# A change to a kernel

A Trainium2 kernel in raw Bass. Each change is traced through the code before it is run; then its result is given, and at the end why.

## The inputs

From the reference program:

~~~python
kernel_name = 'mk_xattn_ffn_d1_seqx_r2_1e09b0'
~~~

The reference program's inputs, by name, type and shape:

~~~text
x: float32 [32, 512, 512]
ctx_1024: float32 [32, 512, 512]
L0_xattn_igate_w: float32 [8, 1536]
L0_xattn_igate_b: float32 [8]
L0_xattn_fgate_w: float32 [8, 1536]
L0_xattn_fgate_b: float32 [8]
L0_xattn_out_w: float32 [512]
L0_ffn_attn_mask: bool [2048, 2048]
L0_ffn_Wg: float32 [512, 16]
L0_ffn_Wq: float32 [16, 512, 64]
L0_ffn_bq: float32 [16, 64]
L0_ffn_Wkv: float32 [16, 512, 128]
L0_ffn_bkv: float32 [16, 128]
L0_ffn_Wo: float32 [16, 64, 512]
L0_ffn_bo: float32 [512]
L0_ffn_ln_g: float32 [512]
L0_ffn_ln_b: float32 [512]
~~~

## The kernel

This version passes the check below. Parts that the changes do not touch are left out, as marked.

~~~python
from contextlib import ExitStack
import concourse.bass as bass
from concourse import mybir
ALU = mybir.AluOpType
ACT = mybir.ActivationFunctionType
AX = mybir.AxisListType
F32 = mybir.dt.float32
BF16 = mybir.dt.bfloat16
P = 128
MASKED = -1.0e30
LOWEST = -3.0e38
LN_EPS = 1e-5
# ... lines 13 to 35 left out
    base = 3 * G - (G + 3) // 4
# ... lines 37 to 39 left out
def after(eng, sem, value):
    if value > 0:
        eng.wait_ge(sem, value)
def recurrence_stage(nc, scope, nb, args, x1_dram, keep):
    x, ctx, consts, gate_w, gate_b, out_w, wg = args
    logits_all, rstd_all = keep
    S, E = x.shape[1:]
    NC, KC, NH = S // P, E // P, 8
    DH = E // NH
    V = DH + 1
    NE = logits_all.shape[2]
# ... lines 51 to 54 left out
    XR, CR, TR, HR, VR, NR = 20, 14, 9, 3, 3, 4
    steps = range(-AHEAD, CHUNKS + BEHIND)
    order = Rings(steps, CHUNKS)
    def sb(name, shape, dt=F32):
        return scope.enter_context(nc.sbuf_tensor("rec_" + name, shape, dt))
    def psum(name):
        return scope.enter_context(nc.psum_tensor("rec_" + name, [P, 4 * P], F32))
    def sem(name):
        return scope.enter_context(nc.semaphore("rec_" + name))
# ... lines 64 to 80 left out
    ident = sb("ident", [P, P])
    triu = sb("triu", [P, P])
    ones = sb("ones", [P, P])
# ... lines 84 to 115 left out
    rows = [sb(f"rows{p}", [P, S], BF16) for p in range(2)]
# ... lines 117 to 131 left out
    o_ps = [psum(f"o_ps{e}") for e in range(2)]
# ... lines 133 to 135 left out
    x_in = [sem(f"x_in{i}") for i in range(8)]
    c_in = [sem(f"c_in{i}") for i in range(8)]
    x1_st = [sem(f"x1_st{i}") for i in range(4)]
    const_in, setup, link_s, mean_set, means = sem("const_in"), sem("setup"), sem("setup_link"), sem("mean_set"), sem("means")
    pool_set = sem("pool_set")
# ... lines 141 to 146 left out
    part0, rest0, part1, rin_done = sem("part0"), sem("rest0"), sem("part1"), sem("rin_done")
# ... lines 148 to 150 left out
    o_full, o_read, u_full, st_done = sem("o_full"), sem("o_read"), sem("u_full"), sem("st_done")
# ... lines 152 to 166 left out
        for dst, src in ((ident[:], consts[0]), (triu[:], consts[1]), (ones[:], consts[2]), (gw_in[:], gate_w),
                         (gbias[:], gate_b), (w8[:], out_w), (wr[:], wg),
                         (kt[:].rearrange("p t k s -> p (t k s)")[:, 0:16 * P], consts[4:20].rearrange("n p f -> p n f")),
                         (qt[:].rearrange("p t k s -> p (t k s)")[:, 0:5 * P], consts[20:25].rearrange("n p f -> p n f"))):
# ... lines 171 to 286 left out
    def _(pe):
# ... lines 288 to 308 left out
        def gate_group(key):
# ... lines 310 to 327 left out
            elif kind == "g_rows":
                small(pe, sm_read, ("cumsum", n))
                for c in range(NC):
                    mm = nc.tensor.transpose(sm_ps[0:NH, c * P:(c + 1) * P], gm[:, 0, c, :], ident[:])
            elif kind == "m_columns":
# ... lines 333 to 335 left out
                mm = nc.tensor.matmul(sm_ps[:, NC * NH:2 * NC * NH], ones[0:NH, :], mend[:].rearrange("p c h -> p (c h)"),
                                      start=True, stop=True)
            elif kind == "rows":
                pe.wait_ge(rin_done, n + 1)
                o = sm_ps[0:64, 0:256].bitcast(BF16)
                for c in range(NC):
                    mm = nc.tensor.transpose(o[:, c * P:(c + 1) * P], rin[:, c].rearrange("p a b h -> p (a b h)"),
                                             ident_bf[:])
            elif kind == "router":
                pe.wait_ge(tp_read, order.transposed["x1", NC * n + NC - 1])
                for k in range(KC):
                    for c in range(NC):
                        mm = nc.tensor.matmul(sm_ps[32 * c:32 * c + 32, 0:P], wrc[:, k, :], yt[:, c, k, :],
                                              start=(k == 0), stop=(k == KC - 1))
            elif kind == "logits":
                mm = nc.tensor.transpose(sm_ps[:, 0:P], lsb[:], ident[:])
            mm.then_inc(sm_full, 1)
        def scores(g):
# ... lines 354 to 356 left out
            for k in range(KC):
                for e in range(2):
                    r = slice(DH * e, DH * (e + 1))
                    mm = nc.tensor.matmul(s_ps[e][:, k * P:(k + 1) * P], kt[r, t, k, :], qt[r, t, k, :],
                                          start=True, stop=True)
            mm.then_inc(s_full, 1)
        def log_inter(G):
# ... lines 364 to 367 left out
            for k in range(KC):
                o = l_ps[:, k * P:(k + 1) * P]
                nc.tensor.matmul(o, sel_q[:, 0, k, :], src[:, c * P:(c + 1) * P], start=(k == 0), stop=False)
                mm = nc.tensor.matmul(o, sel_q[:, 1, k, :], src[:, c * P - 1:c * P].broadcast_to([P, P]),
                                      start=False, stop=(k == KC - 1))
            mm.then_inc(l_full, 1)
        def log_decay(G, e):
# ... lines 375 to 377 left out
            cols = rows[n % 2][:, c * P:(c + 1) * P]
            nc.tensor.matmul(l_ps[:], ident_bf[:], mask_bf[:].rearrange("p k s -> p (k s)"), start=True, stop=False)
            nc.tensor.matmul(l_ps[:], cols, sel_g[:, e].rearrange("p k s -> p (k s)"), start=False, stop=False)
            for k in range(KC):
                mm = nc.tensor.matmul(l_ps[:, k * P:(k + 1) * P], sel_m[:, e, k, :], cols, start=False, stop=(k == KC - 1))
            mm.then_inc(l_full, 1)
        def products(g):
# ... lines 385 to 396 left out
            for e in range(2):
                pe.wait_ge(c_done, 2 * g + e + 1)
                for k in range(KC):
                    for s in range(0, P, DH):
                        mm = nc.tensor.matmul(o_ps[e][s:s + DH, k * V:(k + 1) * V], cmat[e][:, k, s:s + DH],
# ... lines 402 to 404 left out
        def updates(g):
            pe.wait_ge(kw_done, outer(g))
            after(pe, st_done, outer(g) - 1)
            for k in range(KC):
                for e in range(2):
                    h = 2 * k + e
                    mm = nc.tensor.matmul(u_ps[DH * e:DH * (e + 1), k * V:(k + 1) * V], kw[:, outer(g) % 2, h, :],
# ... lines 412 to 444 left out
    def _(act):
# ... lines 446 to 448 left out
        def put(dst, kind, G, scale=1.0):
# ... lines 450 to 470 left out
        def decay(g):
            after(act, st_done, outer(g - 1))
            act.wait_ge(l_read, log_at(g, "inter"))
            for k in range(KC):
                ins = nc.scalar.activation(decayed[:, k, :], state[:, k, :], ACT.Copy, scale=em[g % 2][:, k, P - 1:P])
# ... lines 476 to 519 left out
        def normalise(G):
# ... lines 521 to 523 left out
            nc.scalar.activation(xh[:, G % HR, :], xr[:, G % XR, :], ACT.Identity, bias=xrn[:, G % 4, 1:2],
                                 scale=xrn[:, G % 4, 0:1]).then_inc(x_hat, 1)
# ... lines 526 to 577 left out
    def _(dve):
        vec = nc.vector
        k = [0]
        def link(ins):
            k[0] += 1
            ins.then_inc(link_s, 1)
            dve.wait_ge(link_s, k[0])
        raw = kt[:].rearrange("p t k s -> p (t k s)")
        more = qt[:].rearrange("p t k s -> p (t k s)")
# ... lines 587 to 610 left out
        def weigh(g, e):
# ... lines 612 to 615 left out
            vec.tensor_tensor(cmat[e][:].rearrange("p k s -> p (k s)"), s_ps[e][:],
                              dmat[e][:].rearrange("p k s -> p (k s)"), ALU.mult).then_inc(c_done, 1)
        def inter_queries(G):
            dve.wait_ge(l_read, log_at(G, "inter"))
            if G >= 2:
                dve.wait_ge(o_full, G - 1)
            vec.tensor_tensor(qe[G % 2][:], qt[:, G % TR], em[G % 2][:], ALU.mult).then_inc(qe_done, 1)
        def advance(g):
# ... lines 624 to 628 left out
            else:
                dve.wait_ge(dec_done, 2 * (g // 4) + c)
                vec.tensor_tensor(state[:], decayed[:], up, ALU.add).then_inc(st_done, 1)
# ... lines 632 to 637 left out
        def variances(G):
            dve.wait_ge(sq_done, G + 1)
            after(dve, harg_done, G - 1)
            vec.tensor_reduce(ssum[:, G % 2], sq[:], AX.X, ALU.add).then_inc(ssum_done, 1)
        def head_norm(G):
            dve.wait_ge(hrs_done, G + 1)
            after(dve, x1_done, G - 1)
            vec.tensor_tensor(hn[G % 2][:], num[:, G % NR, :, 0:DH],
                              hrs[:, G % 2].unsqueeze(2).broadcast_to([P, NH, DH]), ALU.mult).then_inc(hn_done, 1)
        def input_moments(G):
            dve.wait_ge(x_in[G % 8], 16 * (G // 8 + 1))
            if G >= 4:
                dve.wait_ge(x_rs, G // 2 - 1)
            vec.bn_stats(xstat[:, G % 2, :], xr[:, G % XR, :]).then_inc(x_link, 1)
# ... lines 652 to 658 left out
        def residual(G):
            x1 = xr[:, G % XR, :]
            dve.wait_ge(hw_done, G + 1)
            vec.tensor_tensor(x1, x1, hn[G % 2][:].rearrange("p h d -> p (h d)"), ALU.add).then_inc(x1_done, 1)
        def token_moments(G):
# ... lines 664 to 666 left out
            vec.bn_stats(ystat[:, G % 2, :], xr[:, G % XR, :]).then_inc(y_link, 1)
            dve.wait_ge(y_link, G + 1)
            vec.bn_aggr(yagg[:, G % (2 * NC), :], ystat[:, G % 2, :]).then_inc(y_var, 1)
        flat = "p c h -> p (c h)"
        def gate_step(key):
# ... lines 672 to 674 left out
            if kind == "gates":
                vec.tensor_scalar(gsb[:], sm_ps[:, 0:P], gbias[:, 0:1], None, ALU.add).then_inc(sm_read, 1)
# ... lines 677 to 679 left out
            elif kind == "cumsum":
                vec.tensor_copy(cums[:].rearrange(flat), sm_ps[:, 0:NC * NH])
                after(dve, rest0, n)
                vec.tensor_tensor(gm[:, 0], gates[p][:, :, 0:NH], sm_ps[:, 0:NC * NH].rearrange("p (c h) -> p c h", c=NC),
                                  ALU.add).then_inc(sm_read, 1)
            elif kind == "g_rows":
# ... lines 686 to 688 left out
                vec.tensor_tensor(mend[:], mrow[:, P - 1::P].unsqueeze(2).broadcast_to([NH, NC, NH]),
                                  ident[0:NH, 0:NH].unsqueeze(1).broadcast_to([NH, NC, NH]), ALU.mult).then_inc(mend_done, 1)
            elif kind == "m_columns":
# ... lines 692 to 694 left out
                vec.tensor_scalar(gm[:, 1], mcol[:, 0], -1.0, None, ALU.mult).then_inc(negm_done, 1)
                vec.tensor_tensor(exarg[:, 0], gm[:, 0], mcol[:, 1], ALU.subtract)
                vec.tensor_tensor(exarg[:, 1], cums[:], mcol[:, 0], ALU.subtract).then_inc(sm_read, 1)
            elif kind == "rows":
                vec.tensor_copy(rows[p][0:64, :], sm_ps[0:64, 0:256].bitcast(BF16)).then_inc(sm_read, 1)
# ... lines 700 to 736 left out
class Shapes:
    def __init__(self, NB, S, E, NE, DH):
        self.NB, self.S, self.E, self.NE, self.DH = NB, S, E, NE, DH
# ... lines 740 to 742 left out
        self.NC = S // P
        self.T = P // self.G
        self.KC = E // P
        assert self.PK == NB and self.TOP == 2 and self.T % 8 == 0
def expert_stage(nc, scope, z, keep, x1_dram, wqkv, bqkv, wo_in, vecs, consts, tables, gather, prepared, vall, att):
# ... lines 748 to 758 stand in the diff
        return scope.enter_context(nc.psum_tensor("exp_" + name, [P, 4 * P], F32))
    def sem(name):
        return scope.enter_context(nc.semaphore("exp_" + name))
    iotab = sb("iotab", [P, NI])
    peak = sb("peak", [P, NB])
    total = sb("total", [P, NB])
    eq = sb("eq", [P, NE, NB])
    left = sb("left", [P, NE, NB])
    m1 = sb("m1", [P, NE])
    first = sb("first", [P, NE])
    second = sb("second", [P, NE])
# ... lines 770 to 777 stand in the diff
    wm = sb("w_means", [P, NE, W3])
    xg = [sb(f"x1_rows{r}", [P, 2, z.E]) for r in range(RING)]
# ... lines 780 to 789 stand in the diff
    mxb = sb("mxb", [K, P])
    tot = sb("tot", [P, K])
    rec = sb("rec", [P, K])
    t_ps = [[psum(f"t_ps{b}{i}") for i in range(2)] for b in range(2)]
    q_ps = [psum(f"q_ps{b}") for b in range(2)]
    m_ps = [psum(f"m_ps{b}") for b in range(2)]
# ... lines 796 to 808 stand in the diff
    x1_rows = x1_dram.rearrange("n s e -> (n s) e")
    @block.sync
    def _(sp):
        def weights(g):
            sp.dma_start(w[:, 4 * g:4 * g + 4], wqkv[:, 4 * g:4 * g + 4]).then_inc(w_in[g], 16)
        weights(0)
        sp.dma_start(iotab[:], consts[26, :, 0:NI]).then_inc(const_in, 16)
        sp.dma_start(ident[:], consts[0]).then_inc(const_in, 16)
        sp.dma_start(tokid[:], consts[25]).then_inc(const_in, 16)
        weights(1)
        sp.dma_start(bias[:], bqkv).then_inc(b_in, 16)
        sp.wait_ge(rows_in[1], 32)
# ... lines 821 to 832 stand in the diff
        def fetch(m):
            c, h = divmod(m, NE)
            if h == 0:
# ... lines 836 to 856 left out
    def _(pe):
        pe.wait_ge(mean_set, 1)
        def weight_means(h):
# ... lines 860 to 862 left out
            for k in range(KC):
                mm = nc.tensor.matmul(m_ps[h % 2][:, 0:W3], mean[:], w[:, h, k, :], start=(k == 0), stop=(k == KC - 1))
            mm.then_inc(mean_full, 1)
        def transposes(m):
# ... lines 867 to 869 left out
            for i in range(2):
                for k in range(KC):
                    mm = nc.tensor.transpose(t_ps[m % 2][i][:, k * P:(k + 1) * P], xg[m % RING][:, i, k * P:(k + 1) * P],
                                             ident[:])
            mm.then_inc(transposed, 1)
        def projections(m):
# ... lines 876 to 879 left out
                pe.wait_ge(q_read, m - 1)
            for i in range(2):
                for k in range(KC):
# ... lines 883 to 893 stand in the diff
        pe.wait_ge(const_in, 48)
        for m in range(UNITS + 1):
            if m < UNITS:
# ... lines 897 to 917 stand in the diff
        pe.wait_ge(max_done, 1)
        nc.tensor.transpose(m_ps[0][0:K, 0:P], mx[:], ident[:]).then_inc(max_full, 1)
        pe.wait_ge(peak_done, 1)
        nc.tensor.matmul(m_ps[1][:, 0:K], mxb[:], ident[0:K, 0:K], start=True, stop=True).then_inc(peak_full, 1)
# ... lines 922 to 925 left out
    def _(act):
# ... lines 927 to 929 left out
        def copy_means(h):
            act.wait_ge(mean_full, h + 1)
            nc.scalar.activation(wm[:, h, :], m_ps[h % 2][:, 0:W3], ACT.Copy).then_inc(mean_read, 1)
        def evict(m):
            act.wait_ge(transposed, m + 1)
            if m >= 2:
                act.wait_ge(q_full, m - 1)
# ... lines 937 to 951 stand in the diff
        for m in range(UNITS):
            c, h = divmod(m, NE)
            evict(m)
            if m + EARLY < NE:
# ... lines 956 to 965 stand in the diff
    def _(dve):
        vec = nc.vector
        n = [0]
        def link(ins):
            n[0] += 1
            ins.then_inc(link_s, 1)
            dve.wait_ge(link_s, n[0])
# ... lines 973 to 979 stand in the diff
            link(vec.tensor_tensor(eq[:], eq[:], iota, ALU.mult))
        def route(c, part):
            probs = probs_all[:, c]
            by_token = probs.rearrange("p h b -> p b h")
            rstd = rstd_all[:, c].unsqueeze(1).broadcast_to(full)
# ... lines 985 to 1011 left out
            elif part == 9:
                link(vec.tensor_reduce(second[:], eq[:], AX.X, ALU.min))
                vec.tensor_tensor(idx[:, c, :, 0], first[:], second[:], ALU.min).then_inc(idx_done, 1)
                vec.tensor_tensor(idx[:, c, :, 1], first[:], second[:], ALU.max).then_inc(idx_done, 1)
# ... lines 1016 to 1030 left out
        def read(m):
# ... lines 1032 to 1035 left out
            for i in range(2):
                rs = rsel[:, c, h, i:i + 1]
                vec.scalar_tensor_tensor(vall[:, c, h, i, :], q_ps[m % 2][:, i * W3 + 2 * DH:(i + 1) * W3], rs,
                                         bias[:, h, 2 * DH:], ALU.mult, ALU.add)
                ins = vec.scalar_tensor_tensor(qk[m % 4][:, i, :], q_ps[m % 2][:, i * W3:i * W3 + 2 * DH], rs,
                                               bias[:, h, 0:2 * DH], ALU.mult, ALU.add)
            ins.then_inc(q_read, 1)
        def logits(m):
# ... lines 1044 to 1068 stand in the diff
        centre(1)
        for part_no in range(10, 14):
            route(0, part_no)
        dve.wait_ge(b_in, 16)
        for m in range(UNITS):
            c, h = divmod(m, NE)
            if m + 2 < NE:
                centre(m + 2)
            read(m)
            if m:
# ... lines 1079 to 1087 stand in the diff
                link(vec.tensor_tensor(var[:], var[:], var[:], ALU.mult))
            if m == 47:
# ... lines 1090 to 1114 stand in the diff
        dve.wait_ge(max_full, 1)
        link(vec.tensor_reduce(mx1[:], m_ps[0][0:K, 0:P], AX.X, ALU.max))
        vec.tensor_scalar(mxb[:], ones[0:K, :], mx1[:, 0:1], None, ALU.mult).then_inc(peak_done, 1)
# ... lines 1118 to 1120 left out
        dve.wait_ge(sum_full, 1)
        link(vec.tensor_reduce(tot[:], t_ps[0][0][:, 0:NC * K].rearrange("p (c k) -> p k c", c=NC), AX.X, ALU.add))
        link(vec.reciprocal(rec[:], tot[:]))
# ... lines 1124 to 1172 stand in the diff
            r = H % XR
# ... lines 1174 to 1213 stand in the diff
            for q in range(4):
# ... lines 1215 to 1221 stand in the diff
            nc.gpsimd.tensor_tensor(rs[H % 2][:], ve[H % 2][:], mhalf[:], ALU.pow).then_inc(rs_done, 1)
            c, n = divmod(H + 2, 8)
            if n < 4 and c + 1 < NC:
                attend(c + 1, n)
# ... lines 1226 to 1322 stand in the diff
        def attend(n):
# ... lines 1324 to 1339 stand in the diff
            dve.wait_ge(zg_done, 4 * H + 4)
            for q in range(4):
# ... lines 1342 to 1358 stand in the diff
            for q in range(4):
                dve.wait_ge(stat_done, 4 * H + q + 1)
                vec.bn_aggr(agg[s][:, q, :], stat[s][:, q, :]).then_inc(agg_done, 1)
# ... lines 1362 to 1364 left out
            for q in range(4):
                vec.scalar_tensor_tensor(zt[H % ZR][:, q, :], zt[H % ZR][:, q, :], agg[s][:, q, 0:1], lg[:],
                                         ALU.subtract, ALU.mult).then_inc(zg_done, 1)
        finish(HALVES - 1)
def program(nc, x, ctx, consts, gate_w, gate_b, out_w, wg, wqkv, bqkv, wo_in, vecs, out, x1_dram):
    NB, S, E = x.shape
    NE = wqkv.shape[1]
    z = Shapes(NB, S, E, NE, wqkv.shape[3] // 3)
    with ExitStack() as kept:
        def sb(name, shape, dt=F32):
            return kept.enter_context(nc.sbuf_tensor(name, shape, dt))
        probs = sb("probs_all", [P, z.NC, NE, NB])
        keep = (probs, sb("rstd_all", [P, z.NC, NB]))
# ... lines 1378 to 1385 stand in the diff
            gather = (scope.enter_context(nc.sbuf_tensor("rowid", [P, z.NC, NE, 2], mybir.dt.uint32)),
                      scope.enter_context(nc.sbuf_tensor("rsel", [P, z.NC, NE, 2], F32)))
            expert_stage(nc, scope, z, keep, x1_dram, wqkv, bqkv, wo_in, vecs, consts, tables, gather, prepared, vall, att)
        with ExitStack() as scope:
            output_stage(nc, scope, z, x1_dram, out, prepared, tables, vall, att)
def shape_constants():
# ... lines 1392 to 1397 left out
    for e in range(2):
        for k in range(4):
            h = 2 * k + e
            for part in range(3):
                c[4 + 4 * e + k, 8 * part + h, :] = 1.0
                c[12 + 4 * e + k, 32 + 8 * part + h, :] = 1.0
    c[20] = np.where(np.arange(128)[:, None] > np.arange(128)[None, :], MASKED, 0.0)
    for k in range(4):
        for e in range(128):
# ... lines 1407 to 1414 stand in the diff
def gate_layout(igate_w, fgate_w):
    import numpy as np
    w = np.concatenate([igate_w, fgate_w], 0)
    return np.ascontiguousarray(w.reshape(16, 3, 4, 128).transpose(3, 1, 2, 0))
def gate_bias_layout(igate_b, fgate_b):
    import numpy as np
    b = np.concatenate([igate_b, fgate_b, np.zeros(16, igate_b.dtype)])
    return np.ascontiguousarray(np.tile(b, 4).reshape(128, 1))
def kernel(**inputs):
# ... lines 1424 to 1426 left out
    a = {k: np.asarray(v) for k, v in inputs.items()}
    rows = lambda v: np.ascontiguousarray(np.broadcast_to(v, (P,) + v.shape))
    wg, wq, wkv, wo = a["L0_ffn_Wg"], a["L0_ffn_Wq"], a["L0_ffn_Wkv"], a["L0_ffn_Wo"]
# ... lines 1430 to 1435 stand in the diff
        "gate_b": gate_bias_layout(a["L0_xattn_igate_b"], a["L0_xattn_fgate_b"]),
# ... lines 1437 to 1443 stand in the diff
    nc = bacc.Bacc("TRN2", target_bir_lowering=False, num_devices=1)
    aps = [nc.dram_tensor(k, v.shape, F32, kind="ExternalInput").ap() for k, v in arrays.items()]
    shape = arrays["in_x"].shape
    out = nc.dram_tensor("out", shape, F32, kind="ExternalOutput").ap()
    x1_dram = nc.dram_tensor("x1_scratch", shape, F32, kind="Internal").ap()
    program(nc, *aps, out, x1_dram)
    return run_bass_kernel_spmd(nc, [arrays], core_ids=[0]).results[0]["out"]
~~~

## The check

Each version is built for the chip and then run in the instruction-level simulator with its race detector on. The run must end, and the outputs must be finite and agree with the reference within bounds. A version can fail by a data race, a semaphore race, a deadlock, NaN or inf, wrong values, a read of memory that it has not written, or a refusal by the build. The simulator fills memory that was never written with NaN and refuses most reads of bytes that still belong to an earlier tile.

## Change 1, to the kernel above

~~~diff
--- before.py
+++ after.py
@@ -748,11 +748,11 @@
     probs_all, rstd_all = keep
     rowid, rsel = gather
     colv, sgs, epsv, tokid, ident = tables
-    wo, lg, lb, bos, cols, hot0 = prepared
+    wo, lg, lb, bo = prepared
     W3, DH, KC, NE, NC, NB = 3 * z.DH, z.DH, z.KC, z.NE, z.NC, z.NB
     UNITS, RING, EARLY = NE * NC, 6, 6
     K = 4 * NE
-    NI = NB + 1 + NC + 5
+    NI = NB + 1 + NC
     def sb(name, shape, dt=F32):
         return scope.enter_context(nc.sbuf_tensor("exp_" + name, shape, dt))
     def psum(name):
@@ -770,8 +770,6 @@
     idx = sb("idx", [P, NC, NE, 2])
     ssel = sb("sigma_sel", [P, NC, NE, 2])
     var = sb("variance", [P, NC, NB])
-    each = sb("each_four", [P, 4 * P])
-    four = sb("four", [P, P, 4])
     w = sb("wqkv", [P, NE, KC, W3])
     bias = sb("bqkv", [P, NE, W3])
     mean = sb("mean_w", [P, P])
@@ -780,10 +778,6 @@
     gt = [sb(f"rows_t{b}", [P, 2, KC, P]) for b in range(2)]
     qk = [sb(f"qk{b}", [P, 2, 2 * DH]) for b in range(4)]
     prod = [sb(f"prod{b}", [P, 4, DH]) for b in range(4)]
-    bo = sb("bo", [P, z.E])
-    rest = sb("bo_rest", [P, z.E])
-    part = sb("bo_part", [P, z.E], BF16)
-    pick = sb("pick", [P, 3])
     ones = sb("ones", [P, P])
     mx = sb("mx", [P, K])
     mx1 = sb("mx1", [K, 1])
@@ -796,13 +790,12 @@
     const_in, link_s = sem("const_in"), sem("link")
     shifted, exp_done, idx_done, rowid_done = sem("shifted"), sem("router_exp"), sem("idx_done"), sem("rowid_done")
     w_in = [sem(f"w_in{g}") for g in range(4)]
-    b_in, bo_in, out_in, mean_set = sem("b_in"), sem("bo_in"), sem("out_in"), sem("mean_set")
+    b_in, out_in, mean_set = sem("b_in"), sem("out_in"), sem("mean_set")
     rows_in = [sem(f"rows_in{r}") for r in range(RING)]
     mean_full, mean_read, centred = sem("mean_full"), sem("mean_read"), sem("centred")
     transposed, evicted = sem("transposed"), sem("evicted")
     q_full, q_read, prod_done, att_done = sem("q_full"), sem("q_read"), sem("prod_done"), sem("att_done")
-    each_done, ip_full, ip_read, sel_done = sem("each_done"), sem("ip_full"), sem("ip_read"), sem("sel_done")
-    sg_full, st_full, cols_done, dist_done = sem("sg_full"), sem("st_full"), sem("cols_done"), sem("dist_done")
+    sel_done, tables_full = sem("sel_done"), sem("tables_full")
     tables_done, max_done, max_full, peak_done = sem("tables_done"), sem("max_done"), sem("max_full"), sem("peak_done")
     peak_full, att_shifted, att_exp, sum_full = sem("peak_full"), sem("att_shifted"), sem("att_exp"), sem("sum_full")
     block = scope.enter_context(nc.Block())
@@ -821,12 +814,12 @@
         weights(2)
         weights(3)
         sp.wait_ge(transposed, NE)
-        sp.dma_start(bo[:], vecs[0]).then_inc(bo_in, 16)
+        sp.dma_start(bo[:], vecs[0, :, 0:KC]).then_inc(out_in, 16)
         sp.dma_start(lg[:], vecs[1]).then_inc(out_in, 16)
         sp.dma_start(lb[:], vecs[2]).then_inc(out_in, 16)
         sp.wait_ge(transposed, 2 * NE)
         sp.dma_start(wo[:], wo_in).then_inc(out_in, 16)
-        sp.wait_ge(out_in, 48)
+        sp.wait_ge(out_in, 64)
     @block.gpsimd
     def _(pool):
         nc.gpsimd.memset(mean[:], 1.0 / z.E).then_inc(mean_set, 1)
@@ -883,11 +876,12 @@
                     mm = nc.tensor.matmul(q_ps[m % 2][:, i * W3:(i + 1) * W3], gt[m % 2][:, i, k, :], w[:, h, k, :],
                                           start=(k == 0), stop=(k == KC - 1))
             mm.then_inc(q_full, 1)
-        def rows_of(ps, table):
-            flat = table[:].rearrange("p c h i -> p (c h i)")
-            to = ps[:].rearrange("p (c b k) -> p b c k", c=NC, b=4)
-            for b in range(4):
-                mm = nc.tensor.matmul(to[:, b], each[:, P * b:P * b + P], flat, start=(b == 0), stop=(b == 3))
+        def by_row(where, table):
+            for c in range(NC):
+                for j in range(4):
+                    mm = nc.tensor.matmul(m_ps[0][32 * j:32 * j + 32, P * where + 32 * c:P * where + 32 * c + 32],
+                                          table[:, c].rearrange("p h i -> p (h i)") if where < 2 else table[:, c],
+                                          ident[:, j::4], start=True, stop=True)
             return mm
         for h in range(EARLY):
             weight_means(h)
@@ -897,21 +891,13 @@
                 transposes(m)
             if m + EARLY < NE:
                 weight_means(m + EARLY)
-            if m == 46:
-                pe.wait_ge(each_done, 1)
+            if m == 50:
+                pe.wait_ge(sel_done, 1)
                 pe.wait_ge(idx_done, 2 * NC)
                 pe.wait_ge(mean_read, NE)
-                rows_of(m_ps[0], idx).then_inc(ip_full, 1)
-            if m == 50:
-                pe.wait_ge(sel_done, 1)
-                rows_of(m_ps[1], ssel).then_inc(sg_full, 1)
-            if m == 52:
-                pe.wait_ge(ip_read, 1)
-                for c in range(NC):
-                    for j in range(4):
-                        mm = nc.tensor.matmul(m_ps[0][32 * j:32 * j + 32, 32 * c:32 * c + 32], var[:, c, :],
-                                              ident[:, j::4], start=(c == 0), stop=(c == NC - 1))
-                mm.then_inc(st_full, 1)
+                by_row(0, idx)
+                by_row(1, ssel)
+                by_row(2, var).then_inc(tables_full, 1)
             if m > 0:
                 projections(m - 1)
         pe.wait_ge(tables_done, 1)
@@ -937,15 +923,6 @@
             for i in range(2):
                 nc.scalar.activation(gt[m % 2][:, i].rearrange("p k s -> p (k s)"), t_ps[m % 2][i][:], ACT.Copy
                                      ).then_inc(evicted, 1)
-        def distance(hp):
-            act.wait_ge(cols_done, 2)
-            act.wait_ge(ip_read, 1)
-            nc.scalar.activation(hot0[:, hp, :], cols[:], ACT.Abs, bias=colv[:, hp:hp + 1], scale=-1.0
-                                 ).then_inc(dist_done, 1)
-        def mark(m):
-            act.wait_ge(dist_done, 2 * NC)
-            h = hot0[:, 4 * m:4 * m + 4, :]
-            nc.scalar.activation(h, h, ACT.Relu, bias=1.0, scale=-1.0)
         router_exp(0)
         for h in range(EARLY):
             copy_means(h)
@@ -956,10 +933,6 @@
                 copy_means(m + EARLY)
             if h == 2 and c + 1 < NC:
                 router_exp(c + 1)
-            if 53 <= m < 61:
-                distance(m - 53)
-            if m in (61, 62):
-                mark(m - 61)
         act.wait_ge(att_shifted, 1)
         nc.scalar.activation(att[:], att[:], ACT.Exp, scale=DH ** -0.5).then_inc(att_exp, 1)
     @block.vector
@@ -973,7 +946,6 @@
         full = [P, NE, NB]
         iota = iotab[:, 0:NB].unsqueeze(1).broadcast_to(full)
         base = iotab[:, NB:NB + 1]
-        ours = iotab[:, NB + 1 + NC:NB + 5 + NC]
         def matches(src, value):
             link(vec.tensor_tensor(eq[:], src, value[:].unsqueeze(2).broadcast_to(full), ALU.is_equal))
         def numbered():
@@ -1044,25 +1016,6 @@
             c, h = divmod(m, NE)
             dve.wait_ge(prod_done, m + 1)
             vec.tensor_reduce(att[:, c, 4 * h:4 * h + 4], prod[m % 4][:], AX.X, ALU.add).then_inc(att_done, 1)
-        def split_bias(part_no):
-            if part_no == 0:
-                dve.wait_ge(bo_in, 16)
-                for k in range(3):
-                    link(vec.tensor_copy(pick[:, k:k + 1], ident[:, k:k + 1]))
-            elif part_no == 1:
-                link(vec.tensor_copy(part[:], bo[:]))
-                link(vec.tensor_tensor(rest[:], bo[:], part[:], ALU.subtract))
-            elif part_no == 2:
-                link(vec.tensor_scalar(bos[:], part[:], pick[:, 0:1], None, ALU.mult))
-                link(vec.tensor_copy(part[:], rest[:]))
-            elif part_no == 3:
-                link(vec.tensor_tensor(rest[:], rest[:], part[:], ALU.subtract))
-                link(vec.scalar_tensor_tensor(bos[:], part[:], pick[:, 1:2], bos[:], ALU.mult, ALU.add))
-            else:
-                link(vec.scalar_tensor_tensor(bos[:], rest[:], pick[:, 2:3], bos[:], ALU.mult, ALU.add))
-        def own(ps):
-            link(vec.tensor_tensor(four[:], ps[:].rearrange("p (k q) -> p k q", q=4),
-                                   ours.unsqueeze(1).broadcast_to([P, P, 4]), ALU.mult))
         for part_no in range(10):
             route(0, part_no)
         centre(0)
@@ -1079,9 +1032,6 @@
                 logits(m - 1)
             if c + 1 < NC:
                 route(c + 1, h)
-            if m == 15:
-                vec.tensor_copy(each[:].rearrange("p (b q) -> p b q", q=4), ident[:].unsqueeze(2).broadcast_to([P, P, 4])
-                                ).then_inc(each_done, 1)
             if m == 31:
                 link(vec.reciprocal(var[:], rstd_all[:]))
             if m == 46:
@@ -1090,25 +1040,12 @@
                 vec.reciprocal(ssel[:].rearrange("p c h i -> p (c h i)"), rsel[:].rearrange("p c h i -> p (c h i)")
                                ).then_inc(sel_done, 1)
             if m == 48:
-                vec.tensor_copy(cols[:, 0:P], tokid[:]).then_inc(cols_done, 1)
-                vec.tensor_scalar(cols[:, P:2 * P], tokid[:], float(P), None, ALU.add).then_inc(cols_done, 1)
                 vec.memset(ones[:], 1.0)
-            if m == 49:
-                dve.wait_ge(ip_full, 1)
-                own(m_ps[0])
-            if m == 50:
-                link(vec.tensor_reduce(colv[:], four[:], AX.X, ALU.add))
-                vec.tensor_scalar(colv[:], colv[:], base, None, ALU.add).then_inc(ip_read, 1)
-            if m == 51:
-                dve.wait_ge(sg_full, 1)
-                own(m_ps[1])
             if m == 52:
-                vec.tensor_reduce(sgs[:], four[:], AX.X, ALU.add)
-            if m == 53:
-                dve.wait_ge(st_full, 1)
-                vec.tensor_scalar(epsv[:], m_ps[0][:, 0:P], LN_EPS, None, ALU.mult).then_inc(tables_done, 1)
-            if 54 <= m < 59:
-                split_bias(m - 54)
+                dve.wait_ge(tables_full, 1)
+                vec.tensor_scalar(colv[:], m_ps[0][:, 0:P], base, None, ALU.add)
+                vec.tensor_copy(sgs[:], m_ps[0][:, P:2 * P])
+                vec.tensor_scalar(epsv[:], m_ps[0][:, 2 * P:3 * P], LN_EPS, None, ALU.mult).then_inc(tables_done, 1)
         logits(UNITS - 1)
         dve.wait_ge(att_done, UNITS)
         vec.tensor_reduce(mx[:], att[:].rearrange("p c k -> p k c"), AX.X, ALU.max).then_inc(max_done, 1)
@@ -1124,49 +1061,49 @@
         link(vec.tensor_tensor(att[:], att[:], rec[:].unsqueeze(1).broadcast_to([P, NC, K]), ALU.mult))
 def output_stage(nc, scope, z, x1_dram, out, prepared, scatter_tables, vall, att):
     colv, sgs, epsv, tokid, ident = scatter_tables
-    wo, lg, lb, bos, cols, hot0 = prepared
-    DH, E, NE, NC, NB = z.DH, z.E, z.NE, z.NC, z.NB
+    wo, lg, lb, bo = prepared
+    DH, E, NE, NC, NB, KC = z.DH, z.E, z.NE, z.NC, z.NB, z.KC
     HP = NE // 2
     NBLK = z.S // 32
-    HALVES = 2 * NBLK
-    XR, ZR = 4, 3
+    TILES = z.S // 4
+    HALVES = TILES // 4
+    XR, ZR, LEAD = 4, 3, 10
     def sb(name, shape, dt=F32):
         return scope.enter_context(nc.sbuf_tensor("out_" + name, shape, dt))
     def psum(name):
         return scope.enter_context(nc.psum_tensor("out_" + name, [P, 4 * P], F32))
     def sem(name):
         return scope.enter_context(nc.semaphore("out_" + name))
-    ones = sb("ones", [P, P], BF16)
     mhalf = sb("mhalf", [P, 4])
-    t1 = sb("part1", [P, NE // 2, DH])
-    av = [[sb(f"av{p}{i}", [P, NE, DH]) for i in range(2)] for p in range(2)]
-    avz = [sb(f"av_t{b}", [P, HP, 32, 2, 2]) for b in range(2)]
-    ao = [sb(f"ao{b}", [P, HP, E]) for b in range(2)]
-    dist = sb("distance", [P, 4, 2 * P])
-    hot = [hot0, sb("hot1", [P, HP, 2 * P])]
+    t1 = sb("part1", [P, HP, DH])
+    av = [sb(f"av{p}", [P, HP, DH]) for p in range(2)]
+    avt = [sb(f"av_t{p}", [P, HP, 2, P]) for p in range(2)]
+    aot = [sb(f"ao_t{p}", [P, KC, 32, 2 * NE]) for p in range(2)]
+    ao = [sb(f"ao{p}", [P, E]) for p in range(4)]
+    dist = sb("distance", [P, P])
+    hot = [sb(f"hot{p}", [P, P]) for p in range(4)]
     xt = [sb(f"x1_half{r}", [P, 4, E]) for r in range(XR)]
     zt = [sb(f"z_half{r}", [P, 4, E]) for r in range(ZR)]
     stat = [sb(f"stat{r}", [P, 4, 6]) for r in range(2)]
     agg = [sb(f"agg{r}", [P, 4, 2]) for r in range(2)]
     ve = [sb(f"ve{r}", [P, 4]) for r in range(2)]
     rs = [sb(f"rs{r}", [P, 4]) for r in range(2)]
-    t_ps = [psum(f"t_ps{i}") for i in range(2)]
-    o_ps = [psum(f"o_ps{i}") for i in range(2)]
-    z_ps = [psum(f"z_ps{r}") for r in range(4)]
+    t_ps = psum("t_ps")
+    p_ps = [psum(f"p_ps{i}") for i in range(2)]
+    r_ps = [psum(f"r_ps{i}") for i in range(2)]
+    z_ps = [psum(f"z_ps{r}") for r in range(3)]
     pool_set = sem("pool_set")
     t0_done, t1_done, av_done = sem("t0_done"), sem("t1_done"), sem("av_done")
     at_full, at_read = sem("at_full"), sem("at_read")
-    o_full, o_read = sem("o_full"), sem("o_read")
+    p_full, p_read, r_full, r_read = sem("p_full"), sem("p_read"), sem("r_full"), sem("r_read")
     dist_done, hot_done, z_full, z_read = sem("dist_done"), sem("hot_done"), sem("z_full"), sem("z_read")
     stat_done, agg_done, ve_done, rs_done = sem("stat_done"), sem("agg_done"), sem("ve_done"), sem("rs_done")
     zg_done, xb_done, out_done = sem("zg_done"), sem("xb_done"), sem("out_done")
     x_in = [sem(f"x_in{r}") for r in range(XR)]
     o_st = [sem(f"o_st{r}") for r in range(XR)]
     block = scope.enter_context(nc.Block())
-    x_view = x1_dram.rearrange("n (b r m j) e -> b m j n r e", r=4, m=2, j=4)
-    o_view = out.rearrange("n (b r m j) e -> b m j n r e", r=4, m=2, j=4)
-    def half_tiles(t, H):
-        return t[:, H // 2 * 8:H // 2 * 8 + 8].rearrange("p (r m) -> p m r", m=2)[:, H % 2]
+    x_view = x1_dram.rearrange("n (b t j) e -> b j n t e", t=4, j=4)
+    o_view = out.rearrange("n (b t j) e -> b j n t e", t=4, j=4)
     @block.sync
     def _(sp):
         def load(H):
@@ -1174,40 +1111,36 @@
             if H >= XR:
                 sp.wait_ge(o_st[r], 64 * (H // XR))
             for j in range(4):
-                sp.dma_start(xt[r][j * NB:(j + 1) * NB], x_view[H // 2, H % 2, j]).then_inc(x_in[r], 16)
+                sp.dma_start(xt[r][j * NB:(j + 1) * NB], x_view[H, j]).then_inc(x_in[r], 16)
         for H in range(3):
             load(H)
         for H in range(HALVES):
             sp.wait_ge(out_done, 4 * (H + 1))
             for j in range(4):
-                sp.dma_start(o_view[H // 2, H % 2, j], xt[H % XR][j * NB:(j + 1) * NB]).then_inc(o_st[H % XR], 16)
+                sp.dma_start(o_view[H, j], xt[H % XR][j * NB:(j + 1) * NB]).then_inc(o_st[H % XR], 16)
             if H + 3 < HALVES:
                 load(H + 3)
         for r in range(XR):
             sp.wait_ge(o_st[r], 64 * (HALVES // XR))
     @block.gpsimd
     def _(pool):
-        for b in range(2):
-            nc.gpsimd.memset(avz[b][:], 0.0)
-        nc.gpsimd.memset(ones[:], 1.0)
         nc.gpsimd.memset(mhalf[:], -0.5).then_inc(pool_set, 1)
         pool.wait_ge(pool_set, 1)
         def attend(c, n):
             i, q = divmod(n, 2)
+            k = 4 * c + n
             hs = slice(8 * q, 8 * q + 8)
             p = att[:, c, :].rearrange("p (h i j) -> p h i j", i=2, j=2)[:, hs, i]
-            dst = av[c % 2][i][:, hs, :]
-            full = [P, NE // 2, DH]
-            if n == 0:
-                after(pool, at_full, 4 * (c - 1))
-            pool.wait_ge(av_done, 4 * c + n)
-            nc.gpsimd.tensor_tensor(dst, vall[:, c, hs, 0, :], p[:, :, 0].unsqueeze(2).broadcast_to(full), ALU.mult
+            full = [P, HP, DH]
+            pool.wait_ge(av_done, k)
+            pool.wait_ge(at_full, k - 1)
+            nc.gpsimd.tensor_tensor(av[n % 2][:], vall[:, c, hs, 0, :], p[:, :, 0].unsqueeze(2).broadcast_to(full), ALU.mult
                                     ).then_inc(t0_done, 1)
             nc.gpsimd.tensor_tensor(t1[:], vall[:, c, hs, 1, :], p[:, :, 1].unsqueeze(2).broadcast_to(full), ALU.mult
                                     ).then_inc(t1_done, 1)
-            pool.wait_ge(t0_done, 4 * c + n + 1)
-            pool.wait_ge(t1_done, 4 * c + n + 1)
-            nc.gpsimd.tensor_tensor(dst, dst, t1[:], ALU.add).then_inc(av_done, 1)
+            pool.wait_ge(t0_done, k + 1)
+            pool.wait_ge(t1_done, k + 1)
+            nc.gpsimd.tensor_tensor(av[n % 2][:], av[n % 2][:], t1[:], ALU.add).then_inc(av_done, 1)
         for n in range(2):
             attend(1, n)
         for H in range(HALVES):
@@ -1215,7 +1148,7 @@
                 pool.wait_ge(z_read, 4 * H + q + 1)
                 nc.gpsimd.tensor_tensor(xt[H % XR][:, q, :], xt[H % XR][:, q, :], lb[:], ALU.add).then_inc(xb_done, 1)
             pool.wait_ge(agg_done, 4 * H + 4)
-            nc.gpsimd.tensor_tensor(ve[H % 2][:], agg[H % 2][:, :, 1], half_tiles(epsv, H), ALU.add).then_inc(ve_done, 1)
+            nc.gpsimd.tensor_tensor(ve[H % 2][:], agg[H % 2][:, :, 1], epsv[:, 4 * H:4 * H + 4], ALU.add).then_inc(ve_done, 1)
             pool.wait_ge(ve_done, H + 1)
             if H >= 2:
                 pool.wait_ge(out_done, 4 * (H - 1))
@@ -1226,97 +1159,95 @@
     @block.scalar
     def _(act):
         act.wait_ge(pool_set, 1)
-        def spread(B):
-            act.wait_ge(at_full, B + 1)
+        def put_sums(k):
+            c, n = divmod(k, 4)
+            i, q = divmod(n, 2)
+            act.wait_ge(at_full, k + 1)
+            if c >= 2:
+                act.wait_ge(p_full, 8 * 4 * (c - 1))
+            nc.scalar.activation(avt[c % 2][:, 4 * q:4 * q + 4, i, :], t_ps[:].rearrange("p (h b) -> p h b", h=4), ACT.Copy
+                                 ).then_inc(at_read, 1)
+        def put_projection(u):
+            B, piece = divmod(u, 8)
+            k, g = divmod(piece, 2)
+            act.wait_ge(p_full, u + 1)
             if B >= 2:
-                act.wait_ge(o_full, 8 * (B - 1))
-            for e in range(2):
-                r = slice(DH * e, DH * (e + 1))
-                ins = nc.scalar.activation(avz[B % 2][r, :, :, e, :],
-                                           t_ps[B % 2][r].rearrange("p (h i b) -> p h b i", h=HP, i=2), ACT.Copy)
-            ins.then_inc(at_read, 1)
-        def evict(B, hp):
-            k = 8 * B + hp
-            act.wait_ge(o_full, k + 1)
-            if B >= 2:
-                act.wait_ge(z_full, 2 * (B - 1))
-            nc.scalar.activation(ao[B % 2][:, hp, :], o_ps[k % 2][:], ACT.Copy, scale=sgs[:, k:k + 1]).then_inc(o_read, 1)
-        def distance(B, hp):
-            k = 8 * B + hp
-            if k >= 12:
-                act.wait_ge(hot_done, 2 * (B - 1) + hp // 4)
-            nc.scalar.activation(dist[:, hp % 4, :], cols[:], ACT.Abs, bias=colv[:, k:k + 1], scale=-1.0
-                                 ).then_inc(dist_done, 1)
-        def mark(B, m):
-            act.wait_ge(dist_done, 8 * (B - 1) + 4 * m + 4)
-            if B >= 2:
-                act.wait_ge(z_full, 2 * (B - 1))
-            nc.scalar.activation(hot[B % 2][:, 4 * m:4 * m + 4, :], dist[:], ACT.Relu, bias=1.0, scale=-1.0
-                                 ).then_inc(hot_done, 1)
-        spread(0)
-        for hp in range(HP):
-            evict(0, hp)
-        spread(1)
-        for H in range(HALVES):
-            B, m = divmod(H, 2)
-            if B + 1 < NBLK:
-                for hp in range(4 * m, 4 * m + 4):
-                    distance(B + 1, hp)
-                mark(B + 1, m)
-                for hp in range(4 * m, 4 * m + 4):
-                    evict(B + 1, hp)
-            if m == 0 and B + 2 < NBLK:
-                spread(B + 2)
+                act.wait_ge(r_full, 8 * (B - 1))
+            nc.scalar.activation(aot[B % 2][:, k, :, NE * g:NE * g + NE],
+                                 p_ps[u % 2][:].rearrange("p (h b) -> p b h", b=32), ACT.Identity, bias=bo[:, k:k + 1]
+                                 ).then_inc(p_read, 1)
+        def put_rows(T):
+            act.wait_ge(r_full, T + 1)
+            if T >= 4:
+                act.wait_ge(z_full, T - 3)
+            nc.scalar.activation(ao[T % 4][:], r_ps[T % 2][:], ACT.Copy, scale=sgs[:, T:T + 1]).then_inc(r_read, 1)
+        def mark(T):
+            if T >= 1:
+                act.wait_ge(hot_done, T)
+            nc.scalar.activation(dist[:], tokid[:], ACT.Abs, bias=colv[:, T:T + 1], scale=-1.0).then_inc(dist_done, 1)
+            act.wait_ge(dist_done, T + 1)
+            if T >= 4:
+                act.wait_ge(z_full, T - 3)
+            nc.scalar.activation(hot[T % 4][:], dist[:], ACT.Relu, bias=1.0, scale=-1.0).then_inc(hot_done, 1)
+        for n in range(4):
+            put_sums(n)
+        for T in range(-LEAD, TILES):
+            if T + LEAD < 8 * NBLK:
+                put_projection(T + LEAD)
+            if 0 <= T + 2 < TILES:
+                put_rows(T + 2)
+            if T >= 0 and T % 32 in (4, 8, 12, 16) and T // 32 + 1 < NC:
+                put_sums(4 * (T // 32 + 1) + T % 32 // 4 - 1)
+            if 0 <= T + 4 < TILES:
+                mark(T + 4)
     @block.tensor
     def _(pe):
-        pe.wait_ge(pool_set, 1)
-        def av_transposes(B):
-            c, rows = B // 4, slice(32 * (B % 4), 32 * (B % 4) + 32)
-            after(pe, at_read, B - 1)
-            for n in range(4):
-                i, q = divmod(n, 2)
-                pe.wait_ge(av_done, 4 * c + n + 1)
-                for hp in range(4 * q, 4 * q + 4):
-                    o = (2 * hp + i) * 32
-                    mm = nc.tensor.transpose(t_ps[B % 2][:, o:o + 32],
-                                             av[c % 2][i][rows, 2 * hp:2 * hp + 2, :].rearrange("p h d -> p (h d)"),
-                                             ident[rows, rows])
+        def sums_by_head(k):
+            pe.wait_ge(av_done, k + 1)
+            after(pe, at_read, k)
+            for m in range(4):
+                mm = nc.tensor.transpose(t_ps[:, m * P:(m + 1) * P],
+                                         av[k % 2][:, 2 * m:2 * m + 2, :].rearrange("p h d -> p (h d)"), ident[:])
             mm.then_inc(at_full, 1)
-        def project(B, hp):
-            k = 8 * B + hp
-            if hp == 0:
-                pe.wait_ge(at_read, B + 1)
-            if k >= 2:
-                pe.wait_ge(o_read, k - 1)
-            o = o_ps[k % 2]
-            nc.tensor.matmul(o[:], ones[:], bos[:], start=True, stop=False)
-            nc.tensor.matmul(o[:], avz[B % 2][:, hp].rearrange("p b e i -> p (b e i)"), wo[:, hp, :],
-                             start=False, stop=True).then_inc(o_full, 1)
-        def scatter(H):
-            B, m = divmod(H, 2)
-            pe.wait_ge(o_read, 8 * (B + 1))
-            if B:
-                pe.wait_ge(hot_done, 2 * B)
-            if H:
-                pe.wait_ge(z_read, 4 * H)
-            for hp in range(HP):
-                for r in range(4):
-                    g = slice(32 * r, 32 * r + 32)
-                    mm = nc.tensor.matmul(z_ps[r][:], hot[B % 2][g, hp, m * P:(m + 1) * P], ao[B % 2][g, hp, :],
-                                          start=(hp == 0), stop=(hp == HP - 1))
-            mm.then_inc(z_full, 1)
-        av_transposes(0)
-        av_transposes(1)
-        for hp in range(HP):
-            project(0, hp)
-        for H in range(HALVES):
-            B, m = divmod(H, 2)
-            if m == 0 and B + 2 < NBLK:
-                av_transposes(B + 2)
-            scatter(H)
-            if B + 1 < NBLK:
-                for hp in range(4 * m, 4 * m + 4):
-                    project(B + 1, hp)
+        def project(u):
+            B, piece = divmod(u, 8)
+            k, g = divmod(piece, 2)
+            c, b = divmod(B, 4)
+            if u % 32 == 0:
+                pe.wait_ge(at_read, 4 * (c + 1))
+            after(pe, p_read, u - 1)
+            for hp in range(4 * g, 4 * g + 4):
+                for e in range(2):
+                    r = slice(DH * e, DH * (e + 1))
+                    o = ((hp - 4 * g) * 2 + e) * 64
+                    mm = nc.tensor.matmul(p_ps[u % 2][:, o:o + 64], wo[r, hp, P * k:P * k + P],
+                                          avt[c % 2][r, hp, :, 32 * b:32 * b + 32],
+                                          start=True, stop=True)
+            mm.then_inc(p_full, 1)
+        def rows(T):
+            B, t = divmod(T, 8)
+            pe.wait_ge(p_read, 8 * (B + 1))
+            after(pe, r_read, T - 1)
+            for k in range(KC):
+                mm = nc.tensor.transpose(r_ps[T % 2][:, P * k:P * k + P],
+                                         aot[B % 2][:, k, 4 * t:4 * t + 4, :].rearrange("p b h -> p (b h)"), ident[:])
+            mm.then_inc(r_full, 1)
+        def scatter(T):
+            pe.wait_ge(r_read, T + 1)
+            pe.wait_ge(hot_done, T + 1)
+            after(pe, z_read, T - 2)
+            nc.tensor.matmul(z_ps[T % 3][:], hot[T % 4][:], ao[T % 4][:], start=True, stop=True).then_inc(z_full, 1)
+        for n in range(4):
+            sums_by_head(n)
+        for T in range(-LEAD, TILES):
+            if T >= 0:
+                scatter(T)
+            if T + LEAD < 8 * NBLK:
+                project(T + LEAD)
+            if 0 <= T + 2 < TILES:
+                rows(T + 2)
+            if T >= 0 and T % 32 in (4, 8, 12, 16) and T // 32 + 1 < NC:
+                sums_by_head(4 * (T // 32 + 1) + T % 32 // 4 - 1)
     @block.vector
     def _(dve):
         vec = nc.vector
@@ -1324,16 +1255,16 @@
             i, q = divmod(n, 2)
             hs = slice(8 * q, 8 * q + 8)
             p = att[:, 0, :].rearrange("p (h i j) -> p h i j", i=2, j=2)[:, hs, i]
-            dst = av[0][i][:, hs, :]
-            full = [P, NE // 2, DH]
+            full = [P, HP, DH]
             after(dve, av_done, n)
-            vec.tensor_tensor(dst, vall[:, 0, hs, 0, :], p[:, :, 0].unsqueeze(2).broadcast_to(full), ALU.mult
+            after(dve, at_full, n - 1)
+            vec.tensor_tensor(av[n % 2][:], vall[:, 0, hs, 0, :], p[:, :, 0].unsqueeze(2).broadcast_to(full), ALU.mult
                               ).then_inc(t0_done, 1)
             vec.tensor_tensor(t1[:], vall[:, 0, hs, 1, :], p[:, :, 1].unsqueeze(2).broadcast_to(full), ALU.mult
                               ).then_inc(t1_done, 1)
             dve.wait_ge(t0_done, n + 1)
             dve.wait_ge(t1_done, n + 1)
-            vec.tensor_tensor(dst, dst, t1[:], ALU.add).then_inc(av_done, 1)
+            vec.tensor_tensor(av[n % 2][:], av[n % 2][:], t1[:], ALU.add).then_inc(av_done, 1)
         def finish(H):
             dve.wait_ge(rs_done, H + 1)
             dve.wait_ge(xb_done, 4 * H + 4)
@@ -1342,17 +1273,17 @@
                 x1 = xt[H % XR][:, q, :]
                 vec.scalar_tensor_tensor(x1, zt[H % ZR][:, q, :], rs[H % 2][:, q:q + 1], x1, ALU.mult, ALU.add
                                          ).then_inc(out_done, 1)
-        for n_piece in range(4):
-            attend(n_piece)
+        for n in range(4):
+            attend(n)
         for H in range(HALVES):
-            B, m = divmod(H, 2)
             s = H % 2
-            dve.wait_ge(z_full, H + 1)
             dve.wait_ge(x_in[H % XR], 64 * (H // XR + 1))
             if H >= ZR:
                 dve.wait_ge(out_done, 4 * (H - ZR + 1))
             for q in range(4):
-                vec.tensor_tensor(zt[H % ZR][:, q, :], z_ps[q][:], xt[H % XR][:, q, :], ALU.add).then_inc(z_read, 1)
+                T = 4 * H + q
+                dve.wait_ge(z_full, T + 1)
+                vec.tensor_tensor(zt[H % ZR][:, q, :], z_ps[T % 3][:], xt[H % XR][:, q, :], ALU.add).then_inc(z_read, 1)
             for q in range(4):
                 dve.wait_ge(z_read, 4 * H + q + 1)
                 vec.bn_stats(stat[s][:, q, :], zt[H % ZR][:, q, :]).then_inc(stat_done, 1)
@@ -1378,8 +1309,7 @@
         with ExitStack() as scope:
             recurrence_stage(nc, scope, NB, (x, ctx, consts, gate_w, gate_b, out_w, wg), x1_dram, keep)
         tables = tuple(sb(name, [P, P]) for name in ("colv", "sigma_rows", "eps_var", "tokid", "ident2"))
-        prepared = (sb("wo", [P, NE // 2, E]), sb("ln_g", [P, E]), sb("ln_b", [P, E]), sb("bo_split", [P, E], BF16),
-                    sb("cols", [P, 2 * P]), sb("hot_first", [P, NE // 2, 2 * P]))
+        prepared = (sb("wo", [P, NE // 2, E]), sb("ln_g", [P, E]), sb("ln_b", [P, E]), sb("bo_t", [P, z.KC]))
         vall = sb("v_all", [P, z.NC, NE, 2, z.DH])
         att = sb("att", [P, z.NC, NE * 4])
         with ExitStack() as scope:
@@ -1407,8 +1337,7 @@
             c[24, e, 8 * k + 2 * k + e // 64] = 1.0 / 64
     c[25] = np.arange(128)
     c[26, :, 0:32] = np.arange(32) - 64.0
-    c[26, :, 32] = np.arange(128) // 4 % 8 * 32 + 64.0
-    c[26, :, 37:41] = np.arange(128)[:, None] % 4 == np.arange(4)
+    c[26, :, 32] = np.arange(128) // 32 * 32 + 64.0
     for k in range(4):
         c[26, :, 33 + k] = np.arange(128) + 128 * k + 64 * 512
     return c
@@ -1430,6 +1359,8 @@
     E, NE = wg.shape
     DH = wq.shape[2]
     wqkv = np.concatenate([wq, wkv], 2).reshape(NE, E // P, P, 3 * DH).transpose(2, 0, 1, 3)
+    bo = np.zeros((P, E), np.float32)
+    bo[:, 0:E // P] = a["L0_ffn_bo"].reshape(E // P, P).T
     arrays = {
         "x": a["x"], "ctx": a["ctx_1024"], "consts": shape_constants(),
         "gate_w": gate_layout(a["L0_xattn_igate_w"], a["L0_xattn_fgate_w"]),
@@ -1437,7 +1368,7 @@
         "out_w": rows(a["L0_xattn_out_w"]), "wg": wg.reshape(E // P, P, NE).transpose(1, 0, 2),
         "wqkv": wqkv, "bqkv": rows(np.concatenate([a["L0_ffn_bq"], a["L0_ffn_bkv"]], 1)),
         "wo": wo.reshape(NE // 2, 2 * DH, E).transpose(1, 0, 2),
-        "vecs": np.stack([rows(a["L0_ffn_bo"]), rows(a["L0_ffn_ln_g"]), rows(a["L0_ffn_ln_b"])]),
+        "vecs": np.stack([bo, rows(a["L0_ffn_ln_g"]), rows(a["L0_ffn_ln_b"])]),
     }
     arrays = {k: np.ascontiguousarray(v) for k, v in arrays.items()}
     arrays = {"in_" + k: v for k, v in arrays.items()}
~~~

### Trace

1. Hunks, in order.
 - expert_stage unpack: `wo, lg, lb, bo = prepared`, NI 41 to 37. Buffers `each`, `four`, `bo`, `rest`, `part`, `pick` go.
 - Semaphores: `bo_in`, `each_done`, `ip_full`, `ip_read`, `sg_full`, `st_full`, `cols_done`, `dist_done` go; `tables_full` comes.
 - sync: `bo` loads as [128, KC] on `out_in`, whose last wait is 64.
 - PE: `by_row` puts three tables in `m_ps[0]` at m=50.
 - Act: `distance` and `mark` leave the expert stage.
 - DVE: `split_bias` and `own` go; the tables are read at m=52.
 - output_stage: new `avt`, `aot`, four `ao`, four `hot`, PSUM 1+2+2+3; the scalar and tensor bodies are rewritten around 128 tiles T.
 - program, constants, host layout: `bo_t`, constant column 32, `bo` packed into `vecs[0]`.

2. Sizes. The 64 units, the 32-wide iota and `P // 32` give NE=16, NC=4, NB=32, S=E=512, KC=4, DH=64. So HP=8, NBLK=16, TILES=128, HALVES=32. PSUM holds 8 one-bank tensors, all eight banks. The output SBUF additions (`aot` 32768 bytes, `avt` 16384, `ao` 8192) replace larger `av`, `ao`, `hot` and `avz`, so the space shrinks.

3. Tables. `by_row` multiplies `table[:, c]` (32 columns) by `ident[:, j::4]` into partitions 32j.., columns 128*where+32c... Row 32j+2h+i, column T=32c+col holds `table[4col+j, c, h, i]`. K is 128 and each j is a column tile. Does `start=True` on later columns hurt earlier ones? It clears written bits, not data, and every group is one matmul, so nothing is lost. Column 32 is `p//32*32+64` and the iota is n-64, so `colv` is 32j+n. The last iota column read is 36, inside NI=37.

4. Table ordering. PE at m=50 waits `sel_done` 1, `idx_done` 8 and `mean_read` 16. DVE squares `var` through `link` at m=46, before `ssel` at 47. DVE m=47 needs projections(47), issued by PE at m=48, so no cycle. DVE waits `tables_full` at 52, and the later PE write of `m_ps[0]` waits `tables_done`. Closed. `out_in` counts bo, lg, lb, wo: 4*16=64, matching the wait.

5. Sums. DVE attend n writes `av[n%2]` after `at_full` n-1, that is, after the transpose of n-2. Pool attend k uses `at_full` k-1 and `av_done` k; at k=4 it waits for all four DVE pieces, so `t1` and the counts pass cleanly between engines. PE `sums_by_head(k)` waits `av_done` k+1 and `at_read` k for the single `t_ps`. Could attend(1,2) after H=0 deadlock? It waits `at_full` 5, from PE at T=4. There scatter(4) needs `z_read` 2, and sums 4 needs Pool's prologue piece. At T=8, 12 and 16 the pieces are 5, 6 and 7. Piece 7 comes from Pool after H=1, which needs `at_full` 6 from T=8. No cycle. For H=6..9 the pieces are 8..11, with the same spacing.

6. avt and aot. `put_sums(8)` at T=36 waits `p_full` 32; u=31 was issued at T=21. project(32) at T=22 waits `at_read` 8, supplied at T=16. `put_projection(16)` at T=6 waits `r_full` 8; rows(7) is issued at T=5. rows(0) at T=-2 waits `p_read` 8, u=7 having been issued at T=-3. For the last block, rows(120) at T=118 waits `p_read` 128, and u=127 is issued at T=117. These close.

7. Tail of the pipeline. `ao[T%4]` and `hot[T%4]` are rewritten after `z_full` T-3, which is scatter(T-4). `dist` waits `hot_done` T. `z_ps[T%3]` waits `z_read` T-2, so tile T-3 has been read. mark(4) at T=0 waits scatter(0), whose r_read comes from T=-2 and whose hot_done comes from T=-4. DVE waits `z_full` per tile and Pool `z_read` 4H+q+1. Ordered.

8. Values. A projection column is (2*hp_local+e)*64+32i+b, so the eviction's h index is 4*hp_local+2e+i. Adding 16g gives 2h+i, matching `sgs` and `colv`. Tile rows are 32j+slot with token 4T+j, and `x_view` uses s=16b+4t+j, the same token. The bias is added once per row before the `sgs` scale, as the old ones-matmul did. `epsv[:, 4H:4H+4]` matches. The arithmetic agrees.

9. Operands of `project`. The stationary `wo[r, hp, ...]` is [64,128]; the moving `avt[c % 2][r, hp, :, 32b:32b+32]` is [64,2,32], 64 columns; both start at partition 64e, so the operands are legal. The output is `p_ps[u % 2][:, o:o + 64]`, all 128 partitions. Where do e=0 and e=1 land? For u=0, hp=0: e=0 uses array rows 0-63 and writes columns 0-63; e=1 uses rows 64-127 and writes columns 64-127. Both write the same bank and the same four quadrants, back to back, with no wait between.

10. Is queue order enough there? The Trainium skill, under PSUM, says that different row tiles may not write one PSUM bank at the same time, that software must order them, and that such writes at four or more fp32 columns raise a collision. Its TensorE page adds that matmuls in different row groups run concurrently, starting about 4 ns apart. Disjoint columns do not help, since the rule goes by bank and quadrant. Every one of the eight (hp, e) steps of every u alternates row tiles in one bank.

11. Is this avoided in the printed passing code? `scores` sends row half e to `s_ps[e]`, the old scatter sent row group r to `z_ps[r]`, and the old projection used zero-padded `avz` with all 128 rows. So the new pairing is the first printed one that puts two row tiles in one bank unordered. The other new matmuls (`by_row`, `rows`, `sums_by_head`, `scatter`) use all 128 rows and do not share the problem.

12. Weighing. Waits, counts, layout and space close. What remains is the PE-to-PE bank conflict in `project`, met at u=0 and on every unit after it. Whether the simulator's detector reports conflicts inside one engine's queue is not shown. Values would be right if it does not. The forecast is a bank conflict, held with moderate confidence.

Verdict before the run: it fails with a data race (chance of passing: 48 in 100).

### Result

The version failed with a data race.

~~~text
PsumBankConflict: PSUM bank conflict (core 0): PE WRITE(out_p_ps0) and the earlier PE WRITE(out_p_ps0) both use PSUM bank 1, partitions 0-31, and nothing orders them: the earlier instruction is PE instruction #12520 and engine PE is only synchronized with PE instructions through #12519. PSUM collision: two Tensor Engine matmuls from different row tiles (stationary operands at SBUF partitions 0 and 64, tiling mode 64x128) write the same PSUM bank quadrant (partitions 0-127 and 0-127) without ordering. The PE array runs different row tiles of one tiling mode concurrently; on trn2 this is NRT error 1004 (PSUM_COLLISION) at 4 or more fp32 columns per matmul and silently wrong sums at 1-2 columns.
Prior Instruction I-34967 :  PE Matmult wait:S[out_at_read]>=4 out=[dt.float32@out_p_ps0_set:[[512, 128], [1, 64]]] in=[dt.float32@out_av_t0_set:[[2048, 64], [128, 2], [1, 32]], dt.float32@wo_set:[[4096, 64], [1, 128]]] start_tensor_calc=True stop_tensor_calc=True tile_size=(64, 128) tile_position=(0, 0) 
Current Instruction I-34968 :  PE Matmult out=[dt.float32@out_p_ps0_set+64:[[512, 128], [1, 64]]] in=[dt.float32@out_av_t0_set+131072:[[2048, 64], [128, 2], [1, 32]], dt.float32@wo_set+262144:[[4096, 64], [1, 128]]] start_tensor_calc=True stop_tensor_calc=True tile_size=(64, 128) tile_position=(64, 0) 
~~~

## Trying a fix

Steps 9 to 11 found this fault. Instructions I-34967 and I-34968 are the e=0 and e=1 matmuls of `project(0)`, at tile positions (0, 0) and (64, 0), both into `out_p_ps0`. A repair can keep each `p_ps` bank to one row tile, as the parity of u allows.

~~~diff
--- before.py
+++ after.py
@@ -1174,7 +1174,7 @@
             if B >= 2:
                 act.wait_ge(r_full, 8 * (B - 1))
-            nc.scalar.activation(aot[B % 2][:, k, :, NE * g:NE * g + NE],
-                                 p_ps[u % 2][:].rearrange("p (h b) -> p b h", b=32), ACT.Identity, bias=bo[:, k:k + 1]
-                                 ).then_inc(p_read, 1)
+            dst = aot[B % 2][:, k].rearrange("p b (h e i) -> p b h e i", e=2, i=2)[:, :, :, g, :]
+            nc.scalar.activation(dst, p_ps[g][:].rearrange("p (h i b) -> p b h i", h=HP, i=2), ACT.Identity,
+                                 bias=bo[:, k:k + 1]).then_inc(p_read, 1)
         def put_rows(T):
             act.wait_ge(r_full, T + 1)
@@ -1217,11 +1217,9 @@
                 pe.wait_ge(at_read, 4 * (c + 1))
             after(pe, p_read, u - 1)
-            for hp in range(4 * g, 4 * g + 4):
-                for e in range(2):
-                    r = slice(DH * e, DH * (e + 1))
-                    o = ((hp - 4 * g) * 2 + e) * 64
-                    mm = nc.tensor.matmul(p_ps[u % 2][:, o:o + 64], wo[r, hp, P * k:P * k + P],
-                                          avt[c % 2][r, hp, :, 32 * b:32 * b + 32],
-                                          start=True, stop=True)
+            r = slice(DH * g, DH * (g + 1))
+            for hp in range(HP):
+                mm = nc.tensor.matmul(p_ps[g][:, 64 * hp:64 * hp + 64], wo[r, hp, P * k:P * k + P],
+                                      avt[c % 2][r, hp, :, 32 * b:32 * b + 32],
+                                      start=True, stop=True)
             mm.then_inc(p_full, 1)
         def rows(T):
~~~

Since g equals u % 2, bank `p_ps[g]` now receives only row half g, eight outputs of 64 columns, which fill its 512. The eviction puts them at 4*hp+2*g+i, which is 2h+i, so `sgs` and `colv` still match. Every count stays one per unit, and no buffer is added. The risks are the eviction's three free dimensions and a later fault that the first one hid; the recounted waits close. Chance of passing: 86 in 100.

The patched version passed the check.

The pass bears out the cause: each `p_ps` bank now takes one row half, with the same two banks and the same number of units. The patch cures the fault, and adds no wait. It gives up the alternation of row halves inside a unit, so the halves can overlap only where one unit follows another. The eviction's new order passed together with it, and the patched version was not run on a chip.

## Why change 1 failed

The deciding rule is in the message and in the Trainium skill on PSUM: different row tiles of one tiling mode may run at once and must not write one bank and quadrant unordered. Disjoint columns and queue order do not help.

Before the change, the zero-padded `avz` gave the projection a stationary operand of all 128 rows, so its bank never met two row tiles.

The fault would show on a chip: 64 fp32 columns per matmul is past the 4 at which PSUM_COLLISION is raised.

The trace in hindsight. The forecast was right, and steps 9 to 11 decided it. One number in step 1 is false: `NB + 1 + NC + 5` is 32+1+4+5 = 42, so `NI` goes from 42 to 37, not from 41; nothing in the forecast rests on it. The message also settles the open doubt of step 12, whether the detector reports a conflict inside one engine's queue: it does. Step 12 named no second fault, and the patched version showed none. Its pass agrees with steps 3 to 7, whose waits and counts it keeps. The column order that step 8 derives is replaced in it, while the row order 2h+i is kept.

To carry over. When a change splits a TensorE contraction into row halves that start at different SBUF partitions, check that matmuls of different row tiles of one tiling mode, issued with no wait or explicit drain between, do not write the same PSUM bank and quadrant, even at disjoint columns.
